# A change to a kernel

A Trainium2 kernel in raw Bass. Each change is traced through the code before it is run; then its result is given, and at the end why.

## The inputs

From the reference program:

~~~python
kernel_name = 'mk_metaformer_d1_conv_nhwc256_r4_3808c6'
~~~

The reference program's inputs, by name, type and shape:

~~~text
x: float32 [4, 32, 32, 64]
L0_conv_ln_g: float32 [64]
L0_conv_ln_b: float32 [64]
L0_conv_in_proj_w: float32 [256, 64]
L0_conv_conv_w: float32 [128, 4]
L0_conv_conv_b: float32 [128]
L0_conv_x_proj_w: float32 [36, 128]
L0_conv_dt_proj_w: float32 [128, 4]
L0_conv_dt_proj_b: float32 [128]
L0_conv_A_log: float32 [128, 16]
L0_conv_D: float32 [128]
L0_conv_out_proj_w: float32 [64, 128]
L0_conv_proj_w: float32 [64, 64]
L0_conv_proj_b: float32 [64]
L0_conv_skip_scale: float32 [1]
L0_ffn_gate_w: float32 [64, 8]
L0_ffn_gate_b: float32 [8]
L0_ffn_w1: float32 [8, 64, 256]
L0_ffn_b1: float32 [8, 256]
L0_ffn_w2: float32 [8, 256, 64]
L0_ffn_b2: float32 [8, 64]
~~~

## The kernel

This version passes the check below. Parts that the changes do not touch are left out, as marked.

~~~python
from contextlib import ExitStack
import concourse.bass as bass
from concourse import mybir
ALU = mybir.AluOpType
ACT = mybir.ActivationFunctionType
AX = mybir.AxisListType.X
F32 = mybir.dt.float32
BF16 = mybir.dt.bfloat16
I32 = mybir.dt.int32
P = 128
B, H, W, C = 4, 32, 32, 64
L = H * W
T = L // P
DI = 2 * C
N = 16
R = 4
TAPS = 4
HALF = 512
E, F = 8, 256
CAP = (B * L * 5 // 4 + E - 1) // E
ET = CAP // P
LN_C_EPS, LN_EPS = 1e-6, 1e-5
R_ONE, R_RES, R_PRB, R_ID, ROW = C, C + 1, 2 * C + 1, 2 * C + 2, 2 * C + 3
# ... lines 24 to 29 stand in the diff
    def __call__(self, ins):
        self.n += 1
        assert self.n <= self.steps
        ins.then_inc(self.sem, 1)
        self.eng.wait_ge(self.sem, self.base + self.n)
    def end(self):
        assert self.n == self.steps, (self.n, self.steps)
def metaformer_layer(nc, x, ln_g, ln_b, in_proj_w, conv_w, conv_b, x_proj_w, dt_proj_w, dt_proj_b, A_log,
                     D, out_proj_w, proj_w, proj_b, skip_scale, gate_w, gate_b, w1, b1, w2, b2, out):
    x_dram = x.rearrange("b h w c -> (b h w) c").rearrange("(b t p) c -> b p t c", b=B, p=P)
# ... lines 40 to 45 stand in the diff
        def sem(name):
            return ctx.enter_context(nc.semaphore(name))
        Bp = ctx.enter_context(nc.psum_tensor("Bp", [P, L], F32))
        Cp = ctx.enter_context(nc.psum_tensor("Cp", [P, L], F32))
        Yp = ctx.enter_context(nc.psum_tensor("Yp", [P, L], F32))
# ... lines 51 to 58 stand in the diff
        revi = sb("revi", [P, T, E], I32)
        ids = sb("ids", [P, B, T], I32)
        resets = sb("resets", [P, E, T + 1])
        mhalf = sb("mhalf", [P, B * T])
        invC = sb("invC", [P, B * T])
# ... lines 64 to 70 left out
        cb = sb("cb", [P, 1])
# ... lines 72 to 89 left out
        b1r = sb("b1r", [2 * E, P])
        b1c = sb("b1c", [P, 2 * E])
        b2s = sb("b2s", [P, E, C])
# ... lines 93 to 118 stand in the diff
        te = sb("te", [P, L])
        dA = sb("dA", [P, 3, L])
# ... lines 121 to 127 stand in the diff
        y2 = sb("y2", [P, T, C])
        bxm = sb("bxm", [P, T, C])
        n2 = sb("n2", [P, T, C + 1])
        bT = sb("bT", [C + 1, L])
        rows = sb("rows", [P, T, ROW])
# ... lines 133 to 137 left out
        before = sb("before", [P, E, T + 1], BF16)
        chosen = sb("chosen", [P, T], I32)
        slot = sb("slot", [P, T], I32)
        fill = sb("fill", [P, ROW])
# ... lines 142 to 160 left out
        h1 = within(prod, 4 * CAP, 2, CAP)
        ye = within(dA, 0, 4, ET, C)
        yo = within(dA, 4 * ET * C, 2, ET, C)
        fin = within(dA, 2 * L, ET, C).bitcast(I32)
        x_first, x_rest = sem("x_first"), sem("x_rest")
# ... lines 166 to 180 stand in the diff
             "b_var3 b_h3 b_tr3 b_h3T b_gate b_ld b_ex b_oh b_pos b_idx b_pool b_dve b_dve2 b_dve3 b_res b_sent l_dve l_var l_rstd").split())
        fill_done = sem("fill_done")
        e_in = [sem(f"e_in{e}") for e in range(E)]
        e_out = [sem(f"e_out{i}") for i in range(2)]
# ... lines 185 to 193 stand in the diff
            return col.unsqueeze(2).broadcast_to([P, col.shape[1], n])
        def first(b):
            return isinstance(b, int) and b == 0
        def last(g):
            return isinstance(g, int) and g == B - 1
        def back_bank(g, stage, q=0):
            if last(g):
                return {"turn": (M1[:, :], M0[:, :])[q], "proj": Bp[:, 0:HALF], "gate": Cp[:, 0:HALF]}[stage]
            return M1[:, :]
        def tiles(psum, n, k=T):
            return psum.rearrange("p (t c) -> p t c", t=k)[:, :, 0:n]
# ... lines 205 to 218 stand in the diff
            for dst, src in ((wi[:, :, :], in_proj_w.rearrange("(h p) c -> p h c", p=P)), (cw[:, :], conv_w),
                             (gcol[:, :], ln_g.unsqueeze(1)), (bcol[:, :], ln_b.unsqueeze(1)),
                             (cb[:, :], conv_b.unsqueeze(1))):
                sp.dma_start(dst, src).then_inc(w_first, 16)
            for dst, src in ((dtb[:, :], dt_proj_b.unsqueeze(1)),
# ... lines 224 to 230 left out
                sp.dma_start(dst, src).then_inc(w_in, 16)
            sp.dma_start(xs_in[:, 1:B], x_dram[1:B].rearrange("b p t c -> p b t c")).then_inc(x_rest, 16)
            for dst, src in ((gw[0:C, :], gate_w), (gw[C:C + 1, :], gate_b.unsqueeze(0)),
                             (w1s[0:C, :, :], w1.rearrange("e c f -> c e f")),
# ... lines 235 to 240 stand in the diff
                             ).then_inc(e_in[e], 16)
        @block.gpsimd
# ... lines 243 to 249 stand in the diff
            po.memset(invC[:, :], 1.0 / C)
            po.memset(zero[:, :], 0)
            po.memset(in_scale[:, :], (1.0 + LN_EPS) / C)
# ... lines 253 to 258 left out
            po.memset(rows[:, :, R_ONE:R_ONE + 1], 1.0)
            po.memset(xnT[:, 0:3], 0.0)
            po.memset(oh[:, :, 0:1], 0.0)
# ... lines 262 to 268 stand in the diff
            po.iota(fill[:, R_ID:R_ID + 1].bitcast(I32), pattern=[[0, 1]], base=NOWHERE,
                    channel_multiplier=0).then_inc(fill_done, 1)
            po.affine_select(out=tri[:, :], in_=tri[:, :], compare_op=ALU.is_gt, fill=0.0, base=0,
# ... lines 272 to 283 stand in the diff
            def rstd(link, s, var_sum, o):
                link(po.tensor_tensor(s[:, o, :], s[:, var_sum, :], invC[:, 0:T], ALU.mult))
                link(po.tensor_tensor(s[:, o + 1, :], s[:, o, :], eps5[:, :], ALU.add))
                link(po.tensor_tensor(s[:, o + 2, :], s[:, o + 1, :], mhalf[:, 0:T], ALU.pow))
            def input_norm(k, b0, b1):
# ... lines 289 to 291 left out
                po.tensor_tensor(fs[:, 1, c], fs[:, 0, c], invC[:, 0:m], ALU.mult).then_inc(n_mean, 1)
                pool.wait_ge(n_mean, k + 1)
                po.tensor_tensor(z, xin, over(fs[:, 1, c], C), ALU.subtract).then_inc(n_xm, 1)
                pool.wait_ge(n_var, k + 1)
                link = Chain(pool, n_rstd, k, 3)
                link(po.tensor_tensor(fs[:, 3, c], fs[:, 2, c], in_scale[:, 0:m], ALU.mult))
                link(po.tensor_tensor(fs[:, 4, c], fs[:, 3, c], in_eps[:, 0:m], ALU.add))
                link(po.tensor_tensor(fs[:, 5, c], fs[:, 4, c], mhalf[:, 0:m], ALU.pow))
# ... lines 300 to 312 stand in the diff
                        pool.wait_ge(f_z, 1)
                        pool.wait_ge(w_fold, 1)
                    po.tensor_tensor(at_tiles(fz, f), at_tiles(fz, f), gskip[:, :].unsqueeze(1).broadcast_to([P, T, C]),
                                     ALU.mult)
                    pool.drain()
                    po.tensor_tensor(at_tiles(skx, f), at_tiles(fz, f), bskip[:, :].unsqueeze(1).broadcast_to([P, T, C]),
                                     ALU.add).then_inc(f_skx, 1)
                if n == 13:
                    pool.wait_ge(f_ln, f + 1)
                    po.tensor_tensor(tabs[:, :], yt_free[:, :], tabs[:, :], ALU.subtract).then_inc(f_less, 1)
                    po.tensor_tensor(trel[:, :], trel[:, :], at(du, f), ALU.add).then_inc(f_high, 1)
            def back(g, n):
# ... lines 325 to 329 left out
                if not last(g) and n in (3, 8):
# ... lines 331 to 335 left out
                    src = (y2[:, :, :], rows[:, :, R_RES:R_RES + C])[k]
                    po.tensor_tensor(bxm[:, :, :], src, over(bs[:, o + 1, :], C), ALU.subtract).then_inc(b_xm, 1)
                    pool.wait_ge(b_xm, 2 * g + k + 1)
                    po.tensor_tensor((n2, rows)[k][:, :, 0:C], bxm[:, :, :], bxm[:, :, :],
                                     ALU.mult).then_inc((b_sq, b_sq3)[k], 1)
                    links[k] = link
                if not last(g) and n in (4, 9):
# ... lines 343 to 348 left out
                    dst = (n2[:, :, 0:C], rows[:, :, 0:C])[k]
                    po.tensor_tensor(dst, bxm[:, :, :], over(bs[:, o + 5, :], C),
                                     ALU.mult).then_inc((b_n2, b_h3)[k], 1)
                if n == 16:
# ... lines 353 to 359 left out
                    po.dma_start(out_dram[bass.ds(g, 1)].rearrange("b p t c -> p (b t) c"),
                                 rows[:, :, R_RES:R_RES + C]).then_inc(b_res, 16)
# ... lines 362 to 364 left out
            input_norm(1, 1, B)
            front(0, 2)
            def step(s, has_front, has_back):
                for n in range(16):
                    if has_back:
# ... lines 370 to 381 stand in the diff
                back(B - 1, n)
            pool.wait_ge(b_res, 16 * B)
            for e in range(E):
                pool.wait_ge(e_yo, e + 1)
                for k in range(ET):
                    po.indirect_dma_start(out_rows, bass.IndirectOffsetOnAxis(
                        ap=xe[e][:, k, R_ID:R_ID + 1].bitcast(I32), axis=0), yo[:, e % 2, k, :], None,
                        bounds_check=B * L - 1, oob_is_err=False).then_inc(e_out[e % 2], 16)
# ... lines 390 to 392 left out
        def _(act):
            ac = nc.scalar
            def act_set():
                ac.preload_act_table_set("natural_log_exp_and_others")
            def front(f, n):
                if n == 0:
                    if first(f):
                        act.wait_ge(w_first, 16 * 5)
                    for q in range(2):
                        act.wait_ge(f_tr, 2 * f + q + 1)
                        ac.activation(xnT[0:C, 3 + q * HALF:3 + (q + 1) * HALF], bank(f, "norm", q)[0:C], ACT.Identity,
                                      bias=bcol[:, :], scale=gcol[:, :])
                        ac.activation(xnT[C:P, 2 + q * HALF:2 + (q + 1) * HALF], bank(f, "norm", q)[0:C],
                                      ACT.Identity, bias=bcol[:, :], scale=gcol[:, :]).then_inc(f_top, 1)
                if first(f):
# ... lines 408 to 415 stand in the diff
                        q = n - 5
                        act.wait_ge(f_mz, q + 1)
                        ins = ac.activation(sz[:, 0, HB[q]], bank(f, "gate", q), ACT.Silu)
                        if q == 1:
                            ins.then_inc(f_gate, 1)
                    if n == 7:
                        act_set()
                else:
# ... lines 424 to 443 stand in the diff
                                  bias=dtb[:, :]).then_inc(f_abs, 1)
                if first(f) and n == 11:
                    act.drain()
                    ac.activation(at(du, f), tabs[:, :], ACT.Exp, scale=-1.0).then_inc(f_exp, 1)
                if first(f) and n == 12:
                    act.wait_ge(f_one, 1)
                    ac.activation(tabs[:, :], bx[:, 0, :], ACT.Ln).then_inc(f_ln, 1)
                    ac.activation(te[:, :], at(du, f), ACT.Square, scale=0.5 ** 0.5).then_inc(f_sq, 1)
                if not first(f) and n in (10, 11):
                    q = n - 10
                    act.wait_ge(f_dt, 2 * f + q + 1)
                    ac.activation(tabs[:, HB[q]], bank(f, "step", q), ACT.Abs, bias=dtb[:, :])
# ... lines 456 to 461 stand in the diff
                if not first(f) and n == 12:
                    act.drain()
# ... lines 464 to 472 stand in the diff
                elif not first(s):
                    act.wait_ge(s_scan, 16 * s - (15 - n) % 3)
                ac.activation(dA[:, n % 3, :], delta[:, :], ACT.Exp, scale=aneg[:, n:n + 1]).then_inc(s_dA, 1)
# ... lines 476 to 487 stand in the diff
                    act.wait_ge((b_tr, b_tr3)[k], 2 * g + q + 1)
                    ac.activation(bT[:, HB[q]], back_bank(g, "turn", q)[0:C + 1], ACT.Copy).then_inc((b_n2T, b_h3T)[k], 1)
                if n == 14:
                    act.wait_ge(b_ld, g + 1)
                    ac.activation(lex[:, :, :], ld[:, :, :], ACT.Exp).then_inc(b_ex, 1)
            ac.preload_act_table(ACT.Silu)
            def input_norm(k, b0, b1):
                act.wait_ge(n_xm, k + 1)
                ac.activation(squares[:, b0 * T:b1 * T, :], fz[:, b0:b1].rearrange("p b t c -> p (b t) c"),
                              ACT.Square).then_inc(n_sq, 1)
            input_norm(0, 0, 1)
            for n in range(8):
                front(0, n)
# ... lines 501 to 507 stand in the diff
                act.wait_ge(f_delta, s + 1)
                decay(s, 0)
                decay(s, 1)
                for n in range(16):
                    scan(s, n)
                    if has_back and n < 10:
                        back(s - 1, n)
                    if has_front:
                        front(s + 1, n)
# ... lines 517 to 523 stand in the diff
                back(B - 1, n)
            def channels(e):
                act.wait_ge(e_tr, e + 1)
                if e >= 2:
                    act.wait_ge(e_up, 2 * (e - 1))
                ac.activation(xT[0:C, e % 2, :], Bp[0:C, 0:CAP], ACT.Copy).then_inc(e_xT, 1)
            channels(0)
            for e in range(E):
# ... lines 532 to 534 left out
                ac.activation(h0[:, e % 2, :], Cp[:, 0:CAP], ACT.Relu, bias=b1c[:, 2 * e:2 * e + 1]).then_inc(e_h0, 1)
                act.wait_ge(e_up, 2 * e + 2)
                ac.activation(h1[:, e % 2, :], Yp[:, 0:CAP], ACT.Relu,
                              bias=b1c[:, 2 * e + 1:2 * e + 2]).then_inc(e_h1, 1)
                if e + 1 < E:
                    channels(e + 1)
        @block.tensor
        def _(pe):
            te_ = nc.tensor
# ... lines 544 to 550 stand in the diff
                te_.transpose(Cp[:, 128:256], taps[:, 2:4, :].rearrange("p k c -> p (k c)"), idn).then_inc(conv_tr, 1)
            def other_weights():
                te_.transpose(Bp[:, 384:416], xbc[:, :], ident[0:2 * N, 0:2 * N])
                te_.transpose(Bp[0:R, 512:640], dtw[:, :], idn)
                te_.transpose(Bp[:, 640:704], wo[:, :], ident[0:C, 0:C])
                te_.transpose(Bp[0:C, 704:768], pw[:, :], ident[0:C, 0:C])
                te_.transpose(Bp[:, 768:784], b1r[:, :], ident[0:2 * E, 0:2 * E]).then_inc(w_tr, 1)
            def weight_products():
                pe.wait_ge(w_ev, 1)
                te_.matmul(Bp[:, 0:P], xdt[:, :], dtwT[:, :], start=True, stop=True)
                te_.matmul(Bp[0:C + 1, 784:784 + C], gfold[:, :], pwT[:, :], start=True, stop=False)
                te_.matmul(Bp[0:C + 1, 784:784 + C], last1[:, :], pb[:, :], start=False, stop=True).then_inc(w_mm, 1)
                pe.wait_ge(w_ready, 1)
# ... lines 564 to 571 stand in the diff
                                                idn)
                        ins.then_inc(f_tr, 1)
                if n in (2, 3):
                    q = n - 2
                    pe.wait_ge(f_top, 2 * f + q + 1)
# ... lines 577 to 580 left out
                    dst = bank(f, "conv", q)
                    te_.matmul(dst, tapA[:, :], xnT[:, q * HALF:(q + 1) * HALF], start=True, stop=False)
                    te_.matmul(dst, tapB[:, :], xnT[:, 2 + q * HALF:2 + (q + 1) * HALF], start=False,
                               stop=True).then_inc(f_mx, 1)
                if n in (4, 5):
                    q = n - 4
                    if not first(f):
# ... lines 588 to 593 stand in the diff
                        pe.wait_ge(f_silu, f + 1)
                    else:
                        if q == 0:
                            pe.wait_ge(f_zr, 2 * f)
# ... lines 598 to 641 stand in the diff
                    for t in range(T):
                        ins = te_.matmul(M0[:, t * C:(t + 1) * C], yt[:, t * P:(t + 1) * P], woT[:, :], start=True,
                                         stop=True)
                    ins.then_inc(b_op, 1)
                if n in (4, 5, 10, 11):
                    k, q = n // 10, (n - 4) % 6
                    if q == 0:
                        pe.wait_ge((b_n2, b_h3)[k], g + 1)
                        pe.wait_ge((b_y2, b_t1)[k], g + 1)
# ... lines 651 to 653 left out
                    src = (n2, rows)[k]
                    for t in range(4):
                        ins = te_.transpose(back_bank(g, "turn", q)[0:C + 1, t * P:(t + 1) * P], src[:, 4 * q + t, 0:C + 1], idn)
                    ins.then_inc((b_tr, b_tr3)[k], 1)
                if n == 6:
                    for t in range(T):
# ... lines 660 to 663 left out
                        ins = te_.matmul(back_bank(g, "proj")[:, t * C:(t + 1) * C], bT[:, t * P:(t + 1) * P], PW[:, :], start=True,
                                         stop=True)
                    ins.then_inc(b_pr, 1)
                if n == 12:
                    pe.wait_ge(late_in, 16 * 5)
                    for t in range(T):
# ... lines 670 to 673 left out
                        ins = te_.matmul(back_bank(g, "gate")[:, t * E:(t + 1) * E], bT[:, t * P:(t + 1) * P], gw[:, :], start=True,
                                         stop=True)
                    ins.then_inc(b_gate, 1)
# ... lines 677 to 683 left out
            for n in range(7):
                front(0, n)
# ... lines 686 to 713 stand in the diff
                        pe.wait_ge(f_top, 2 * s + 3)
# ... lines 715 to 729 stand in the diff
                add_state(B - 1, n)
            for n in range(17):
                back(B - 1, n)
            def turn(e):
# ... lines 734 to 736 left out
                for k in range(ET):
                    ins = te_.transpose(Bp[0:C, k * P:(k + 1) * P], xe[e][:, k, 0:C], idn)
                ins.then_inc(e_tr, 1)
            def up(e):
                pe.wait_ge(e_xT, e + 1)
                for k, dst in enumerate((Cp, Yp)):
                    if e:
                        pe.wait_ge((e_h0, e_h1)[k], e)
                    for c in (slice(0, HALF), slice(HALF, CAP)):
                        ins = te_.matmul(dst[:, c], w1s[:, e, k * P:(k + 1) * P], xT[:, e % 2, c], start=True,
                                         stop=True)
                    ins.then_inc(e_up, 1)
            def down(e):
# ... lines 750 to 753 left out
                for k in range(ET):
                    for i, hid in enumerate((h0, h1)):
                        ins = te_.matmul((M0, M1)[e % 2][:, k * C:(k + 1) * C], hid[:, e % 2, k * P:(k + 1) * P],
                                         w2s[:, e, i, :], start=(i == 0), stop=(i == 1))
                ins.then_inc(e_dn, 1)
            pe.wait_ge(b_idx, B)
# ... lines 760 to 774 left out
        def _(dve):
# ... lines 776 to 783 left out
                ve.reduce_sum(fs[:, 2, c], squares[:, c, :], X).then_inc(n_var, 1)
            def normed_tiles(f):
# ... lines 786 to 798 stand in the diff
                        ve.tensor_tensor(tabs[:, :], bx[:, 1, :], tabs[:, :], ALU.subtract).then_inc(f_less, 1)
                    dve.wait_ge(f_less, f + 1)
                    dve.wait_ge(f_sq, f + 1)
                    ve.tensor_scalar(small[:, :], at(du, f), 2.0 ** -10, None, ALU.is_lt)
                    dve.drain()
                    ve.copy_predicated(tabs[:, :], small[:, :], te[:, :]).then_inc(f_pick, 1)
                if n == 15:
                    dve.wait_ge(f_pick, f + 1)
                    dve.wait_ge(f_high, f + 1)
                    if not first(f):
                        dve.wait_ge(s_dA, 16 * f)
                    ve.tensor_tensor(delta[:, :], trel[:, :], tabs[:, :], ALU.subtract).then_inc(f_delta, 1)
                    dve.wait_ge(f_delta, f + 1)
# ... lines 812 to 834 stand in the diff
                link(ve.tensor_tensor(bxm[:, :, :], src, over(bs[:, o + 1, :], C), ALU.subtract))
                link(ve.tensor_tensor(dst, bxm[:, :, :], bxm[:, :, :], ALU.mult))
                link(ve.reduce_sum(bs[:, o + 2, :], dst, X))
                link.end()
                ve.tensor_scalar(bs[:, o + 4, :], bs[:, o + 2, :], 1.0 / C, LN_EPS, ALU.mult, ALU.add).then_inc(l_var, 1)
                dve.wait_ge(l_rstd, k + 1)
                ve.tensor_tensor(dst, bxm[:, :, :], over(bs[:, o + 5, :], C), ALU.mult).then_inc(done, 1)
            def back(g, n):
                if n == 0:
                    dve.wait_ge(s_sum, 16 * g + 16)
                    ve.scalar_tensor_tensor(yt[:, :], at(u, g), Dcol[:, :], Yp[:, :], ALU.mult,
                                            ALU.add).then_inc(b_yt, 1)
                    dve.wait_ge(b_yt, g + 1)
                    dve.wait_ge(f_gate, g + 1)
                    ve.tensor_tensor(yt[:, :], yt[:, :], at(sz, g), ALU.mult).then_inc(b_yg, 1)
                if n == 2:
                    dve.wait_ge(b_op, g + 1)
                    dve.wait_ge(f_skx, g + 1)
                    ve.tensor_tensor(y2[:, :, :], tiles(M0[:, :], C), at_tiles(skx, g), ALU.add).then_inc(b_y2, 1)
# ... lines 854 to 858 left out
                if not last(g) and n in (3, 8):
                    k = n // 8
                    dve.wait_ge((b_sq, b_sq3)[k], g + 1)
                    ve.reduce_sum(bs[:, 10 * k + 2, :], (n2, rows)[k][:, :, 0:C], X).then_inc((b_var, b_var3)[k], 1)
                if n == 7:
# ... lines 864 to 868 left out
                    ve.tensor_tensor(t1, tiles(back_bank(g, "proj"), C), at_tiles(xs_in, g), ALU.add).then_inc(b_t1, 1)
                    dve.wait_ge(b_t1, g + 1)
# ... lines 871 to 874 left out
                if n == 13:
# ... lines 876 to 879 left out
                    ve.tensor_tensor(ld[:, :, :], lg, over(bs[:, 20, :], E), ALU.subtract).then_inc(b_ld, 1)
# ... lines 881 to 888 left out
                    ve.tensor_tensor_scan(before[:, :, :].rearrange("p e t -> p (e t)"),
                                          resets[:, :, :].rearrange("p e t -> p (e t)"),
                                          oh[:, :, :].rearrange("p e t -> p (e t)"), 0.0, ALU.mult,
                                          ALU.add).then_inc(b_oh, 1)
# ... lines 893 to 895 left out
                if n == 15:
# ... lines 897 to 911 left out
                    ve.tensor_tensor(chosen[:, :], bs[:, 26, :], bs[:, 25, :], ALU.add).then_inc(b_idx, 1)
# ... lines 913 to 916 left out
            for k in range(TAPS):
                ins = ve.tensor_scalar(taps[:, k, :], wi[:, 0, :], cw[:, k:k + 1], None, ALU.mult)
            ins.then_inc(taps_done, 1)
            input_squares(0, one)
            dve.wait_ge(conv_tr, 1)
            for dst, src in ((tapA[:, :], Cp[:, 0:128]), (tapB[:, :], Cp[:, 128:256]), (wzT[:, :], Cp[0:C, 256:384])):
                ins = ve.tensor_copy(dst, src)
# ... lines 924 to 945 stand in the diff
                dve.wait_ge(f_abs, q + 1)
                ve.tensor_scalar(trel[:, HB[q]], bank(0, "step", q), dtb[:, :], 0.0, ALU.add, ALU.max)
            input_squares(1, rest_of_x)
            dve.wait_ge(f_exp, 1)
            ve.tensor_scalar(bx[:, 0, :], at(du, 0), 1.0, None, ALU.add).then_inc(f_one, 1)
            dve.wait_ge(f_one, 1)
# ... lines 952 to 958 stand in the diff
                drive(s, 0)
                if has_front:
                    normed_tiles(s + 1)
                for n in range(16):
                    scan(s, n)
                    if has_back:
                        back(s - 1, n)
                    if has_front:
                        front(s + 1, n)
# ... lines 968 to 974 stand in the diff
                back(B - 1, n)
            ve.memset(xT[C:P, :, :], 0.0).then_inc(e_zero, 1)
            dve.wait_ge(late_in, 16 * 5)
            for e in range(E):
# ... lines 979 to 981 left out
                ve.tensor_tensor(y, tiles((M0, M1)[e % 2][:, 0:ET * C], C, ET),
                                 b2s[:, e, :].unsqueeze(1).broadcast_to([P, ET, C]), ALU.add).then_inc(e_y, 1)
                dve.wait_ge(e_y, e + 1)
                link(ve.tensor_tensor(y, y, xe[e][:, :, R_PRB:R_PRB + 1].broadcast_to([P, ET, C]), ALU.mult))
                ve.tensor_tensor(diff, y, y, ALU.subtract).then_inc(e_diff, 1)
# ... lines 987 to 994 left out
                ve.tensor_tensor(yo[:, e % 2], cl, xe[e][:, :, R_RES:R_RES + C], ALU.add).then_inc(e_yo, 1)
# ... lines 996 to 1019 left out
~~~

## The check

Each version is built for the chip and then run in the instruction-level simulator with its race detector on. The run must end, and the outputs must be finite and agree with the reference within bounds. A version can fail by a data race, a semaphore race, a deadlock, NaN or inf, wrong values, a read of memory that it has not written, or a refusal by the build. The simulator fills memory that was never written with NaN and refuses most reads of bytes that still belong to an earlier tile. The race detector takes semaphore waits and drains, with what follows from them, as order. Queue order serves between TensorE's matmuls and transposes, except in the row-tile case below; on another engine it does not order a compute instruction's write after an earlier compute instruction's read, whatever the distance. It also counts as data races, when nothing orders them, two engines on one PSUM bank and 32-partition quadrant, reads included; two matmuls from different row tiles of one tiling mode into one bank and quadrant; and two Pool instructions in which different Q7 cores both read or both write the same 16 partitions, the cores being counted from each operand's start partition. A wait on an engine's compute instruction covers its earlier compute instructions. Most reads of SBUF or PSUM bytes last written under another tensor's name are refused, padding included.

## Change 1, to the kernel above

~~~diff
--- before.py
+++ after.py
@@ -24,6 +24,7 @@
 NOWHERE = 1 << 20
 SENT = 16 * T
 BC_ALONE = 16
+CSLOTS = 4
 class Chain:
     def __init__(self, eng, sem, turn, steps):
         self.eng, self.sem, self.base, self.steps, self.n = eng, sem, turn * steps, steps, 0
@@ -40,6 +41,7 @@
     out_rows = out.rearrange("b h w c -> (b h w) c")
     out_dram = out_rows.rearrange("(b t p) c -> b p t c", b=B, p=P)
     slots_dram = nc.dram_tensor("slots", (E * CAP, ROW), F32, kind="Internal").ap()
+    c_rows = nc.dram_tensor("c_rows", (B, N, L), F32, kind="Internal").ap()
     with ExitStack() as ctx:
         def sb(name, shape, dt=F32):
             return ctx.enter_context(nc.sbuf_tensor(name, shape, dt))
@@ -51,8 +53,7 @@
         M0 = ctx.enter_context(nc.psum_tensor("M0", [P, HALF], F32))
         M1 = ctx.enter_context(nc.psum_tensor("M1", [P, HALF], F32))
         ident = sb("ident", [P, P])
-        sel1 = sb("sel1", [96, 2 * N], BF16)
-        sel = sb("sel", [96, 2 * N, P], BF16)
+        sel = sb("sel", [P, N, P])
         tri = sb("tri", [P, P], BF16)
         ones = sb("ones", [P, P], BF16)
         revc = sb("revc", [P, T, E])
@@ -93,26 +94,23 @@
         tapA = sb("tapA", [P, P])
         tapB = sb("tapB", [P, P])
         wzT = sb("wzT", [C, P])
-        bcT = sb("bcT", [P, 2 * N])
-        identb = sb("identb", [P, P], BF16)
+        bcT = sb("bcT", [P, 4, 2 * N])
         dtwT = sb("dtwT", [R, P])
         woT = sb("woT", [P, C])
         pwT = sb("pwT", [C, C])
         wdt = sb("wdt", [P, P])
         PW = sb("PW", [C + 1, C])
         xs_in = sb("xs_in", [P, B, T, C])
-        u = sb("u", [P, B, L])
-        sz = sb("sz", [P, B, L])
+        u = sb("u", [P, 2, L])
+        sz = sb("sz", [P, 2, L])
         delta = sb("delta", [P, L])
-        du = sb("du", [P, B, L])
-        parts = sb("parts", [96, B, L], BF16)
+        du = sb("du", [P, 2, L])
+        bcs = sb("bcs", [P, 2, L])
         fs = sb("fs", [P, 6, B * T])
         fz = sb("fz", [P, B, T, C])
         skx = fz
         zt = sb("zt", [P, T, C + 1])
         xnT = sb("xnT", [P, L + 3])
-        rest = sb("rest", [P, T, 2 * N])
-        bc = sb("bc", [P, T, 3, 2 * N], BF16)
         small = sb("small", [P, L], mybir.dt.uint8)
         tabs = sb("tabs", [P, L])
         trel = sb("trel", [P, L])
@@ -121,7 +119,7 @@
         bx = sb("bx", [P, 2, L])
         h = sb("h", [P, 3, L])
         prod = sb("prod", [P, 4, L])
-        csb = sb("csb", [P, 2, L])
+        csb = sb("csb", [P, CSLOTS, L])
         yt = sb("yt", [P, L])
         yt_free = yt
         bs = sb("bs", [P, 28, T])
@@ -166,15 +164,15 @@
         w_first, w_in, late_in = sem("w_first"), sem("w_in"), sem("late_in")
         pool_const, pool_init = sem("pool_const"), sem("pool_init")
         sel_done, taps_done = sem("sel_done"), sem("taps_done")
+        c_stored = sem("c_stored")
+        c_in = [sem(f"c_in{i}") for i in range(CSLOTS)]
         conv_tr, conv_ev, w_fold, w_tr, w_ev, w_mm, w_ready, aneg_done, a_exp = map(
             sem, "conv_tr conv_ev w_fold w_tr w_ev w_mm w_ready aneg_done a_exp".split())
         n_sum, n_mean, n_xm, n_sq, n_var, n_rstd, n_z = map(sem, "n_sum n_mean n_xm n_sq n_var n_rstd n_z".split())
-        (f_z, f_tr, f_top, f_mx, f_xcr, f_mz, f_zr, f_silu, f_gate, f_skx, f_bc, f_hi, f_rest, f_mid, f_lo, f_btr,
-         f_parts, f_dt, f_am, f_abs, f_exp, f_one, f_ln, f_sq, f_less, f_high, f_pick, f_delta, f_du) = map(sem, (
-             "f_z f_tr f_top f_mx f_xcr f_mz f_zr f_silu f_gate f_skx f_bc f_hi f_rest f_mid f_lo f_btr "
-             "f_parts f_dt f_am f_abs f_exp f_one f_ln f_sq f_less f_high f_pick f_delta f_du").split())
-        s_B, s_mul, s_dA, s_scan, s_C, s_ccp, s_pD, s_pP, s_sum = map(sem, (
-            "s_B s_mul s_dA s_scan s_C s_ccp s_pD s_pP s_sum").split())
+        (f_z, f_tr, f_top, f_mx, f_xcr, f_mz, f_zr, f_silu, f_gate, f_skx, f_bc, f_row, f_dt, f_am, f_abs, f_exp, f_one, f_ln, f_sq, f_less, f_high, f_pick, f_delta, f_du) = map(sem, (
+             "f_z f_tr f_top f_mx f_xcr f_mz f_zr f_silu f_gate f_skx f_bc f_row "
+             "f_dt f_am f_abs f_exp f_one f_ln f_sq f_less f_high f_pick f_delta f_du").split())
+        s_B, s_mul, s_dA, s_scan, s_pP, s_sum = map(sem, "s_B s_mul s_dA s_scan s_pP s_sum".split())
         (b_yt, b_yg, b_op, b_y2, b_sum, b_xm, b_sq, b_var, b_n2, b_tr, b_n2T, b_pr, b_t1, b_sum3, b_sq3,
          b_var3, b_h3, b_tr3, b_h3T, b_gate, b_ld, b_ex, b_oh, b_pos, b_idx, b_pool, b_dve, b_dve2, b_dve3, b_res, b_sent, l_dve, l_var, l_rstd) = map(sem, (
              "b_yt b_yg b_op b_y2 b_sum b_xm b_sq b_var b_n2 b_tr b_n2T b_pr b_t1 b_sum3 b_sq3 "
@@ -185,9 +183,9 @@
         e_zero, e_tr, e_xT, e_up, e_h0, e_h1, e_dn, e_y, e_yo, e_dve, e_diff = map(sem, (
             "e_zero e_tr e_xT e_up e_h0 e_h1 e_dn e_y e_yo e_dve e_diff").split())
         def at(buf, b):
-            return buf[:, bass.ds(b, 1), :].rearrange("p b l -> p (b l)")
+            return buf[:, b % 2, :]
         def at_half(buf, b, q):
-            return buf[:, bass.ds(b, 1), q * HALF:(q + 1) * HALF].rearrange("p b l -> p (b l)")
+            return buf[:, b % 2, q * HALF:(q + 1) * HALF]
         def at_tiles(buf, b):
             return buf[:, bass.ds(b, 1), :, :].rearrange("p b t c -> p (b t) c")
         def over(col, n):
@@ -205,14 +203,13 @@
         HB = [slice(0, HALF), slice(HALF, L)]
         def bank(f, stage, q):
             if stage == "rows" or stage == "norm":
-                return {"norm": (M0, M1), "rows": (M1,)}[stage][q][:, :]
+                return {"norm": (M0, M1), "rows": (M1, M0 if first(f) else M1)}[stage][q][:, :]
             if not first(f):
                 return (M1 if (stage, q) == ("conv", 0) else M0)[:, :]
             return {"conv": Yp, "gate": Cp, "step": Yp}[stage][:, HB[q]]
-        def rows_psum(f):
-            return bank(f, "rows", 0)[:, 0:T * 2 * N].rearrange("p (t r) -> p t r", t=T)
+        def spread_bank(n):
+            return (Bp, Cp)[n % 2][:, :]
         block = ctx.enter_context(nc.Block())
-        M0b = M0[:, :].bitcast(BF16)
         @block.sync
         def _(sp):
             sp.dma_start(xs_in[:, 0], x_dram[0]).then_inc(x_first, 16)
@@ -235,6 +232,20 @@
                              (w2s[:, :, :, :], w2.rearrange("e (h f) c -> f e h c", h=2)),
                              (b2s[:, :, :], b2.unsqueeze(0).broadcast_to([P, E, C]))):
                 sp.dma_start(dst, src).then_inc(late_in, 16)
+            def store_rows(s):
+                sp.wait_ge(f_row, 2 * s + 2)
+                sp.dma_start(c_rows[s], bcs[N:2 * N, s % 2, :]).then_inc(c_stored, 16)
+            store_rows(0)
+            for s in range(B):
+                sp.wait_ge(c_stored, 16 * (s + 1))
+                for n in range(N):
+                    k = N * s + n
+                    if k >= CSLOTS:
+                        sp.wait_ge(s_pP, k - CSLOTS + 1)
+                    sp.dma_start(csb[:, k % CSLOTS, :], c_rows[s, n:n + 1, :].broadcast_to([P, L])
+                                 ).then_inc(c_in[k % CSLOTS], 16)
+                    if n == 13 and s + 1 < B:
+                        store_rows(s + 1)
             sp.wait_ge(b_sent, 16 + SENT * B)
             for e in range(E):
                 sp.dma_start(xe[e], slots_dram[e * CAP:(e + 1) * CAP, :].rearrange("(k p) r -> p k r", p=P)
@@ -243,7 +254,6 @@
         def _(pool):
             po = nc.gpsimd
             po.memset(ident[:, :], 0.0).then_inc(pool_init, 1)
-            po.memset(sel1[:, :], 0.0).then_inc(pool_init, 1)
             po.memset(tri[:, :], 1.0).then_inc(pool_init, 1)
             po.memset(ones[:, :], 1.0)
             po.memset(mhalf[:, :], -0.5)
@@ -262,7 +272,7 @@
             po.memset(fill[:, :], 0.0).then_inc(fill_done, 1)
             po.iota(revi[:, :, :], pattern=[[0, T], [-1, E]], base=E, channel_multiplier=0)
             po.iota(ids[:, :, :], pattern=[[L, B], [P, T]], base=0, channel_multiplier=1).then_inc(pool_init, 1)
-            pool.wait_ge(pool_init, 4)
+            pool.wait_ge(pool_init, 3)
             pool.wait_ge(fill_done, 1)
             po.affine_select(out=ident[:, :], in_=ident[:, :], compare_op=ALU.not_equal, fill=1.0, base=0,
                              pattern=[[-1, P]], channel_multiplier=1)
@@ -272,12 +282,8 @@
                              pattern=[[1, P]], channel_multiplier=-1)
             po.memset(resets[:, :, 0:1], 0.0)
             po.memset(last1[:, C:C + 1], 1.0)
-            for k in range(3):
-                po.affine_select(out=sel1[:, :], in_=sel1[:, :], compare_op=ALU.not_equal, fill=1.0, base=-32 * k,
-                                 pattern=[[-1, 2 * N]], channel_multiplier=1).then_inc(pool_const, 1)
-                pool.wait_ge(pool_const, k + 1)
             po.tensor_copy(revc[:, :, :], revi[:, :, :]).then_inc(pool_const, 1)
-            pool.wait_ge(pool_const, 4)
+            pool.wait_ge(pool_const, 1)
             pool.wait_ge(fill_done, 2)
             po.dma_start(slots_dram.rearrange("(k p) r -> p k r", p=P),
                          fill[:, :].unsqueeze(1).broadcast_to([P, E * ET, ROW])).then_inc(b_sent, 16)
@@ -300,13 +306,12 @@
                 link.end()
                 po.tensor_tensor(z, z, over(fs[:, 5, c], C), ALU.mult).then_inc(n_z, 1)
             def scan(s, n):
-                j = n // 2
-                pool.wait_ge(s_ccp, 8 * s + j + 1)
-                pool.wait_ge(s_scan, 16 * s + n + 1)
-                if not (first(s) and j < 2):
-                    pool.wait_ge(s_sum, 16 * s + n - 3)
-                po.tensor_tensor(prod[:, 2 + j % 2, :], h[:, 1 + j % 2, :], csb[:, j % 2, :],
-                                 ALU.mult).then_inc(s_pP, 1)
+                k = N * s + n
+                pool.wait_ge(c_in[k % CSLOTS], 16 * (k // CSLOTS + 1))
+                pool.wait_ge(s_scan, k + 1)
+                if k >= 4:
+                    pool.wait_ge(s_sum, k - 3)
+                po.tensor_tensor(prod[:, k % 4, :], h[:, k % 3, :], csb[:, k % CSLOTS, :], ALU.mult).then_inc(s_pP, 1)
             def front(f, n):
                 if n == 2:
                     if first(f):
@@ -370,12 +375,11 @@
                         back(s - 1, n)
                     if has_front:
                         front(s + 1, n)
-                    if n % 2:
-                        scan(s, n)
+                    scan(s, n)
                 if has_back:
                     back(s - 1, 16)
             step(0, True, False)
-            with pool.Fori(1, B - 1) as s:
+            for s in range(1, B - 1):
                 step(s, True, True)
             step(B - 1, False, True)
             for n in range(17):
@@ -408,8 +412,7 @@
                     if n in (3, 4):
                         q = n - 3
                         act.wait_ge(f_mx, q + 1)
-                        ac.activation(u[:, 0, HB[q]], bank(f, "conv", q), ACT.Silu, bias=cb[:, :])
-                        ins = ac.activation(yt_free[:, HB[q]], bank(f, "conv", q), ACT.Silu, bias=cb[:, :])
+                        ins = ac.activation(u[:, 0, HB[q]], bank(f, "conv", q), ACT.Silu, bias=cb[:, :])
                         if q == 1:
                             ins.then_inc(f_silu, 1)
                     if n in (5, 6):
@@ -424,20 +427,26 @@
                     if n in (3, 4):
                         q = n - 3
                         act.wait_ge(f_mx, 2 * f + q + 1)
+                        if f >= 2:
+                            act.wait_ge(b_yt, f - 1)
                         ac.activation(at_half(u, f, q), bank(f, "conv", q), ACT.Identity, bias=cb[:, :]).then_inc(f_xcr, 1)
                     if n in (5, 6):
                         q = n - 5
                         act.wait_ge(f_mz, 2 * f + q + 1)
+                        if f >= 2:
+                            act.wait_ge(b_yg, f - 1)
                         ac.activation(at_half(sz, f, q), M0[:, :], ACT.Copy).then_inc(f_zr, 1)
                     if n == 7:
                         act.drain()
-                        ac.activation(yt_free[:, :], at(u, f), ACT.Silu)
                         ac.activation(at(u, f), at(u, f), ACT.Silu).then_inc(f_silu, 1)
                         ac.activation(at(sz, f), at(sz, f), ACT.Silu).then_inc(f_gate, 1)
                         act_set()
-                if n == (BC_ALONE if first(f) else 9):
-                    act.wait_ge(f_bc, f + 1)
-                    ac.activation(bc[:, :, 0, :], rows_psum(f), ACT.Copy).then_inc(f_hi, 1)
+                for q in range(2):
+                    if n == (BC_ALONE if first(f) else 9 + q):
+                        act.wait_ge(f_bc, 2 * f + q + 1)
+                        if f >= 2 and q == 0:
+                            act.wait_ge(c_stored, 16 * (f - 1))
+                        ac.activation(bcs[:, f % 2, HB[q]], bank(f, "rows", q), ACT.Copy).then_inc(f_row, 1)
                 if first(f) and n in (10, 11):
                     act.wait_ge(f_dt, n - 9)
                     ac.activation(tabs[:, HB[n - 10]], bank(f, "step", n - 10), ACT.Abs,
@@ -456,6 +465,8 @@
                     ac.activation(trel[:, HB[q]], bank(f, "step", q), ACT.Relu, bias=dtb[:, :]).then_inc(f_am, 1)
                 if not first(f) and n == 11:
                     act.drain()
+                    if f >= 2:
+                        act.wait_ge(s_mul, 16 * (f - 1))
                     ac.activation(at(du, f), tabs[:, :], ACT.Exp, scale=-1.0)
                     act.drain()
                     ac.activation(yt_free[:, :], at(du, f), ACT.Copy, bias=1.0)
@@ -464,9 +475,6 @@
                     ac.activation(tabs[:, :], yt_free[:, :], ACT.Ln)
                     ac.activation(yt_free[:, :], yt_free[:, :], ACT.Copy, bias=-1.0).then_inc(f_ln, 1)
                     ac.activation(te[:, :], at(du, f), ACT.Square, scale=0.5 ** 0.5).then_inc(f_sq, 1)
-                if n == 13:
-                    act.wait_ge(f_btr, f + 1)
-                    ac.activation(at(parts, f), M0b[0:96, :], ACT.Copy).then_inc(f_parts, 1)
             def decay(s, n):
                 if n >= 3:
                     act.wait_ge(s_scan, 16 * s + n - 2)
@@ -476,12 +484,6 @@
             def scan(s, n):
                 if n + 2 < 16:
                     decay(s, n + 2)
-                if n % 2:
-                    j = n // 2
-                    act.wait_ge(s_C, 16 * s + n + 1)
-                    if not (first(s) and j < 2):
-                        act.wait_ge(s_pP, 8 * s + j - 1)
-                    ac.activation(csb[:, j % 2, :], Cp[:, :], ACT.Copy).then_inc(s_ccp, 1)
             def back(g, n):
                 if n in (5, 6, 10, 11):
                     k, q = n // 10, (n - 5) % 5
@@ -501,7 +503,7 @@
             act.wait_ge(w_in, 16 * 13)
             ac.activation(aneg[:, :], alog[:, :], ACT.Exp).then_inc(a_exp, 1)
             input_norm(1, 1, B)
-            for n in (10, 11, BC_ALONE, 12, 13):
+            for n in (10, 11, BC_ALONE, 12):
                 front(0, n)
             act.wait_ge(aneg_done, 1)
             def step(s, has_front, has_back):
@@ -517,7 +519,7 @@
                     if has_back and n >= 10:
                         back(s - 1, n)
             step(0, True, False)
-            with act.Fori(1, B - 1) as s:
+            for s in range(1, B - 1):
                 step(s, True, True)
             step(B - 1, False, True)
             for n in range(17):
@@ -544,7 +546,7 @@
             idn = ident[:, :]
             def conv_weights():
                 pe.wait_ge(w_first, 16 * 5)
-                pe.wait_ge(pool_const, 4)
+                pe.wait_ge(pool_const, 1)
                 te_.transpose(Cp[0:C, 256:384], wi[:, 1, :], idn)
                 pe.wait_ge(taps_done, 1)
                 te_.transpose(Cp[:, 0:128], taps[:, 0:2, :].rearrange("p k c -> p (k c)"), idn)
@@ -564,8 +566,9 @@
             def front(f, n):
                 if n == 0:
                     pe.wait_ge(f_z, f + 1)
-                    if not first(f):
-                        pe.wait_ge(f_parts, f)
+                    pe.wait_ge(f_row, 2 * f)
+                    if f >= 2:
+                        pe.wait_ge(f_am, 2 * f - 2)
                     for q in range(2):
                         for t in range(4):
                             ins = te_.transpose(bank(f, "norm", q)[0:C + 1, t * P:(t + 1) * P], zt[:, 4 * q + t, :],
@@ -588,6 +591,16 @@
                         pe.wait_ge((f_xcr, f_zr)[q], 2 * f - q)
                     te_.matmul(bank(f, "gate", q), wzT[:, :], xnT[0:C, 3 + q * HALF:3 + (q + 1) * HALF], start=True,
                                stop=True).then_inc(f_mz, 1)
+                if n in (8, 9) and not (first(f) and n == 9):
+                    for q in ((0, 1) if first(f) else (n - 8,)):
+                        if q == 0:
+                            pe.wait_ge(f_silu, f + 1)
+                            if f >= 2:
+                                pe.wait_ge(b_t1, f - 1)
+                        elif not first(f):
+                            pe.wait_ge(f_row, 2 * f + 1)
+                        te_.matmul(bank(f, "rows", q), bcT[:, :, :].rearrange("p k r -> p (k r)"), at_half(u, f, q),
+                                   start=True, stop=True).then_inc(f_bc, 1)
                 if n in (9, 10):
                     q = n - 9
                     if first(f):
@@ -598,44 +611,20 @@
                         else:
                             pe.wait_ge(f_am, 2 * f - 1)
                     te_.matmul(bank(f, "step", q), wdt[:, :], at_half(u, f, q), start=True, stop=True).then_inc(f_dt, 1)
-                if n == 8:
-                    pe.wait_ge(f_silu, f + 1)
-                    if not (isinstance(f, int) and f <= 1):
-                        pe.wait_ge(b_t1, f - 1)
-                    for t in range(T):
-                        ins = te_.matmul(bank(f, "rows", 0)[:, t * 2 * N:(t + 1) * 2 * N], yt_free[:, t * P:(t + 1) * P], bcT[:, :],
-                                         start=True, stop=True)
-                    ins.then_inc(f_bc, 1)
-                if n == 12:
-                    pe.wait_ge(f_lo, f + 1)
-                    if not first(f):
-                        pe.wait_ge(f_am, 2 * f)
-                    for t in range(T):
-                        ins = te_.transpose(M0b[0:96, t * P:(t + 1) * P],
-                                            bc[:, t, :, :].rearrange("p k r -> p (k r)"), identb[:, :])
-                    ins.then_inc(f_btr, 1)
-            def spread(dst, row, s, done):
+            def spread(s, n):
+                if s or n >= 2:
+                    pe.wait_ge(s_scan, 16 * s + n - 1)
                 for q in range(2):
-                    ins = te_.matmul(dst[:, HB[q]], sel[:, row, :], at_half(parts, s, q), start=True, stop=True)
-                ins.then_inc(done, 1)
+                    ins = te_.matmul(spread_bank(n)[:, HB[q]], sel[:, n, :], bcs[:, s % 2, HB[q]], start=True, stop=True)
+                ins.then_inc(s_B, 1)
             def add_state(s, n):
-                j = n // 2
-                pe.wait_ge((s_pD, s_pP)[n % 2], 8 * s + j + 1)
+                pe.wait_ge(s_pP, 16 * s + n + 1)
                 if n == 0 and not first(s):
                     pe.wait_ge(b_yt, s)
                 for q in range(2):
-                    ins = te_.matmul(Yp[:, HB[q]], idn, prod[:, 2 * (n % 2) + j % 2, HB[q]], start=(n == 0),
+                    ins = te_.matmul(Yp[:, HB[q]], idn, prod[:, (16 * s + n) % 4, HB[q]], start=(n == 0),
                                      stop=(n == 15), skip_group_check=True)
                 ins.then_inc(s_sum, 1)
-            def spread_B(s, n):
-                pe.wait_ge(s_mul, 16 * s + n)
-                spread(Bp, n, s, s_B)
-            def spreads(s, n):
-                if n + 2 < 16:
-                    spread_B(s, n + 2)
-                if n + 1 < 16:
-                    pe.wait_ge((s_pD, s_ccp)[n % 2], 8 * s + n // 2 + 1)
-                    spread(Cp, N + n + 1, s, s_C)
             def back(g, n):
                 if n == 1:
                     pe.wait_ge(b_yg, g + 1)
@@ -686,28 +675,18 @@
             pe.wait_ge(w_fold, 1)
             other_weights()
             weight_products()
-            for n in (9, 10, 8, 12):
+            for n in (9, 10, 8):
                 front(0, n)
             pe.wait_ge(sel_done, 1)
-            sums = [[], [0], []] + [[n - 2] for n in range(3, 16)]
             def step(s, has_front, has_back):
-                pe.wait_ge(f_parts, s + 1)
-                if has_back:
-                    pe.wait_ge(s_mul, 16 * s)
-                spread(Bp, 0, s, s_B)
-                if has_back:
-                    pe.wait_ge(s_ccp, 8 * s)
-                spread(Cp, N, s, s_C)
+                pe.wait_ge(f_row, 2 * s + 2)
+                spread(s, 0)
                 if has_back:
                     add_state(s - 1, 14)
-                spread_B(s, 1)
+                spread(s, 1)
                 if has_back:
                     add_state(s - 1, 15)
                 for n in range(16):
-                    for m in sums[n]:
-                        add_state(s, m)
-                    if n in (4, 6):
-                        spreads(s, n)
                     if has_front:
                         front(s + 1, n)
                     if has_front and n == 1:
@@ -715,15 +694,17 @@
                     if has_front and n == 4:
                         pe.wait_ge(f_xcr, 2 * s + 1)
                     if has_front and n == 10:
-                        pe.wait_ge(f_rest, s + 2)
+                        pe.wait_ge(f_row, 2 * s + 4)
                     if has_back:
                         back(s - 1, n)
-                    if n not in (4, 6):
-                        spreads(s, n)
+                    if n + 2 < 16:
+                        spread(s, n + 2)
+                    if 1 <= n < 15:
+                        add_state(s, n - 1)
                 if has_back:
                     back(s - 1, 16)
             step(0, True, False)
-            with pe.Fori(1, B - 1) as s:
+            for s in range(1, B - 1):
                 step(s, True, True)
             step(B - 1, False, True)
             for n in range(14, 16):
@@ -786,13 +767,6 @@
                 dve.wait_ge(n_z, 1 if first(f) else 2)
                 ve.tensor_copy(zt[:, :, 0:C], at_tiles(fz, f)).then_inc(f_z, 1)
             def front(f, n):
-                if n == 9:
-                    dve.wait_ge(f_hi, f + 1)
-                    ve.tensor_tensor(rest[:, :, :], rows_psum(f), bc[:, :, 0, :], ALU.subtract).then_inc(f_rest, 1)
-                    dve.wait_ge(f_rest, f + 1)
-                    ve.tensor_copy(bc[:, :, 1, :], rest[:, :, :]).then_inc(f_mid, 1)
-                    dve.wait_ge(f_mid, f + 1)
-                    ve.tensor_tensor(bc[:, :, 2, :], rest[:, :, :], bc[:, :, 1, :], ALU.subtract).then_inc(f_lo, 1)
                 if n == 14:
                     if first(f):
                         dve.wait_ge(f_ln, 1)
@@ -812,23 +786,17 @@
                     ve.tensor_tensor(at(du, f), delta[:, :], at(u, f), ALU.mult).then_inc(f_du, 1)
             def drive(s, n):
                 dve.wait_ge(s_B, 16 * s + n + 1)
-                ve.tensor_tensor(bx[:, n % 2, :], Bp[:, :], at(du, s), ALU.mult).then_inc(s_mul, 1)
+                ve.tensor_tensor(spread_bank(n), spread_bank(n), at(du, s), ALU.mult).then_inc(s_mul, 1)
             def scan(s, n):
-                j, own = n // 2, n % 2 == 0
-                hb = h[:, 0 if own else 1 + j % 2, :]
-                if not own and not (first(s) and j < 2):
-                    dve.wait_ge(s_pP, 8 * s + j - 1)
-                dve.wait_ge(s_mul, 16 * s + n + 1)
-                dve.wait_ge(s_dA, 16 * s + n + 1)
-                ve.tensor_tensor_scan(hb, dA[:, n % 3, :], bx[:, n % 2, :], 0.0, ALU.mult, ALU.add).then_inc(s_scan, 1)
+                k = N * s + n
+                if k >= 3:
+                    dve.wait_ge(s_pP, k - 2)
+                dve.wait_ge(s_mul, k + 1)
+                dve.wait_ge(s_dA, k + 1)
+                ve.tensor_tensor_scan(h[:, k % 3, :], dA[:, n % 3, :], spread_bank(n), 0.0, ALU.mult,
+                                      ALU.add).then_inc(s_scan, 1)
                 if n + 1 < 16:
                     drive(s, n + 1)
-                if own:
-                    dve.wait_ge(s_scan, 16 * s + n + 1)
-                    dve.wait_ge(s_C, 16 * s + n + 1)
-                    if not (first(s) and j < 2):
-                        dve.wait_ge(s_sum, 16 * s + n - 3)
-                    ve.tensor_tensor(prod[:, j % 2, :], Cp[:, :], hb, ALU.mult).then_inc(s_pD, 1)
             def last_norm(k, src, dst, done):
                 link, o = Chain(dve, l_dve, k, 4), 10 * k
                 link(ve.tensor_scalar(bs[:, o + 1, :], bs[:, o, :], 1.0 / C, None, ALU.mult))
@@ -924,22 +892,21 @@
             ins.then_inc(conv_ev, 1)
             normed_tiles(0)
             dve.wait_ge(w_in, 16 * 13)
-            dve.wait_ge(pool_const, 4)
+            dve.wait_ge(pool_const, 1)
             ve.tensor_scalar(gfold[:, 0:C], ident[0:C, 0:C], gcol[:, :], None, ALU.mult)
             ve.tensor_copy(gfold[:, C:C + 1], bcol[:, :])
-            ve.tensor_copy(identb[:, :], ident[:, :])
             ve.tensor_scalar(gskip[:, :], gskip[:, :], skcol[:, :], None, ALU.mult)
             ve.tensor_scalar(bskip[:, :], bskip[:, :], skcol[:, :], None, ALU.mult).then_inc(w_fold, 1)
             input_sum(1, rest_of_x)
             dve.wait_ge(w_tr, 1)
-            for dst, src in ((bcT[:, :], Bp[:, 384:416]), (dtwT[:, :], Bp[0:R, 512:640]), (woT[:, :], Bp[:, 640:704]),
+            for dst, src in ((bcT[:, :, :], Bp[:, 384:416].unsqueeze(1).broadcast_to([P, 4, 2 * N])), (dtwT[:, :], Bp[0:R, 512:640]), (woT[:, :], Bp[:, 640:704]),
                              (pwT[:, :], Bp[0:C, 704:768]), (b1c[:, :], Bp[:, 768:784])):
                 ins = ve.tensor_copy(dst, src)
             ins.then_inc(w_ev, 1)
             dve.wait_ge(w_mm, 1)
             ve.tensor_copy(wdt[:, :], Bp[:, 0:P])
             ve.tensor_copy(PW[:, :], Bp[0:C + 1, 784:784 + C]).then_inc(w_ready, 1)
-            ve.tensor_copy(sel[:, :, :], sel1[:, :].unsqueeze(2).broadcast_to([96, 2 * N, P])).then_inc(sel_done, 1)
+            ve.tensor_copy(sel[:, :, :], ident[:, 0:N].unsqueeze(2).broadcast_to([P, N, P])).then_inc(sel_done, 1)
             dve.wait_ge(a_exp, 1)
             ve.tensor_scalar(aneg[:, :], aneg[:, :], -1.0, None, ALU.mult).then_inc(aneg_done, 1)
             for q in range(2):
@@ -952,7 +919,7 @@
             ve.tensor_scalar(bx[:, 1, :], bx[:, 0, :], -1.0, None, ALU.add)
             ve.tensor_tensor(trel[:, :], trel[:, :], at(du, 0), ALU.add).then_inc(f_high, 1)
             dve.wait_ge(f_high, 1)
-            for n in (9, 14, 15):
+            for n in (14, 15):
                 front(0, n)
             def step(s, has_front, has_back):
                 dve.wait_ge(f_du, s + 1)
@@ -968,7 +935,7 @@
                 if has_back:
                     back(s - 1, 16)
             step(0, True, False)
-            with dve.Fori(1, B - 1) as s:
+            for s in range(1, B - 1):
                 step(s, True, True)
             step(B - 1, False, True)
             for n in range(17):
~~~

### Trace

**Step 1. Hunks in order.**
- `CSLOTS = 4`; new DRAM tensor `c_rows` (B, N, L) F32.
- `sel1` and `identb` go; `sel` becomes F32 [P, N, P]; `bcT` becomes [P, 4, 2N]; `u`, `sz`, `du` drop to two slots; `parts`, `rest`, `bc` go; `bcs` [P, 2, L] is new; `csb` grows to 4 slots.
- Semaphores: `c_stored`, `c_in[4]`, `f_row` added; f_hi..f_parts, `s_C`, `s_ccp`, `s_pD` removed.
- `at` and `at_half` use `b % 2`; "rows" uses M1/M0 for frame 0, else M1; `spread_bank` alternates Bp and Cp.
- SP stores C rows to DRAM and broadcasts them into `csb`.
- Pool: constants, and every `prod` multiply. ACT: WAR waits, `bcs` copy, no `csb` copy. PE: rows matmul, `spread`, `add_state` order. DVE: product in place in PSUM, h[k % 3].
- Every `Fori` becomes a Python loop.

**Step 2. Space.** `u`, `sz`, `du` free 3 × 8192 B; `rest`, `bc`, `identb`, `sel1` free 2880 B; `csb` adds 8192 B and `bcT` 384 B; `sel` stays 8192 B, and `bcs` replaces `parts` at 8192 B. The net is a shrink of about 18 KiB. PSUM is unchanged.

**Step 3. Constants.** `pool_init` is raised by the `ident` and `tri` memsets and the `ids` iota: 3, and the wait is 3. `pool_const` is raised only by the `revc` copy: 1, with printed waits at 1. That copy is later than the `affine_select` on `ident`, so a wait on it covers `ident`. `sel` is copied from `ident[:, 0:N]` by DVE after its `pool_const` wait, and PE waits `sel_done`. sel[p, n, :] is 1 only at p = n.

**Step 4. Rows.** `bcT` holds four copies of the 32 columns, so the matmul yields 128 rows: 0..15 B, 16..31 C, then repeats. All 128 rows of `bcs` are written, so the K=128 `spread` meets no NaN. Row n is B's. SP stores `bcs[N:2 * N, ...]`, which is C. Shapes [16, L] match.

**Step 5. DRAM path.** Is `c_rows` read before it lands? `sp.wait_ge(c_stored, 16 * (s + 1))` precedes each frame's loads. Can two stores blend in the count? Store s+1 is issued only after that full wait, so no. Per slot, load k waits `s_pP` k-3, meaning Pool finished k-4, and Pool had waited `c_in` for that load. For k=0..3 there is no wait; k=4 waits 1; k=63 waits 60. One DMA per `c_in` is in flight.

**Step 6. SP order.** `store_rows(s+1)` sits before loads 14 and 15. Could its `f_row` wait depend on them? `f_row` 2s+4 comes from ACT front(s+1, 10). ACT has by then waited for scan 9 (`decay(s, 12)`, s_scan 16s+10). Scan 9 needs Pool product 6. PE front 9 comes after `add_state(s, 7)`. Nothing there needs load 14, so there is no cycle.

**Step 7. `bcs` reuse.** ACT writes frame f over f-2. SP's read is closed by `c_stored` 16(f-1): f=2 waits 16, f=3 waits 32. PE's spreads of f-2 are earlier than its `f_bc` matmul, which ACT waits.

**Step 8. Two-slot buffers.** u: frame f-2 is last read by DVE back(f-2, 0), whose `b_yt` is f-1, exactly the wait; PE readers precede `f_mx`. sz: `b_yg` f-1. du: the drives of f-2 end at `s_mul` 16(f-1), again the wait. Frame 1 uses fresh slots. In step 1 DVE back(0, 0) needs `add_state(0, 15)`, issued before PE's loop, so ACT front(2, 3) is reached.

**Step 9. Bp and Cp.** `spread(s, n)` waits s_scan 16s+n-1, which is scan n-2 on the same bank pair. s=1, n=0 waits 15 (scan 14, Bp); n=1 waits 16 (scan 15, Cp). Frame 0, n=0: Bp's last DVE read precedes `w_ready`. n=1: the Silu reads of Cp precede `f_row` 2 on ACT. DVE's product has one PSUM input and a 4-byte PSUM output; the Trainium skill's PSUM page allows both. The scan waits `s_mul`. ACT no longer touches these banks in the steps. `start=True` overwrites DVE's data on the next spread.

**Step 10. h and prod.** DVE scan k waits s_pP k-2, Pool product k-3, the prior user of h[k % 3]; at k=3 that is 1, at k=63 it is 61. Pool waits s_sum k-3, which is add_state k-4. PE reads `prod[(16s+n) % 4]`, the slot Pool wrote. Adds 0..13 run at n=1..14, and 14, 15 at the next step or after the loop: none is lost.

**Step 11. M0 and M1.** Frame 0 writes rows to M1 and M0, and front(1, 0) waits `f_row` 2. For f≥2, n=8 waits `b_t1` f-1 before M1, q=1 waits `f_row` 2f+1, and back's turn at n=10 waits `f_row` 2s+4. With the n=12 block its `f_am` 2f wait has gone. Who writes M0 next in a printed line? front(f+1, 0) waits `f_am` 2(f+1)-2 = 2f. In step 3 there is no front, and back(2, 1) writes M0 after `b_yg` 3. DVE reached that through `f_du` 4, whose chain includes `f_high`; Pool raised it after `f_ln`, an ACT instruction behind the second Relu. Order holds. DVE reads of M1 by back(s-2) are covered by `f_z`, a later DVE copy.

**Step 12. Removed waits on DVE.** `f_hi` also ordered the Silu of `u` before the `du` product. It is now ordered by `f_sq` from ACT n=12, later than n=7. `yt_free` is no longer written at n=7; its write at n=11 follows `f_mx`, a PE instruction behind the read of `yt` by back n=1. Its last Pool reader precedes `f_delta`, which ACT waits.

**Step 13. Cycles.** Pool scan k is last in its turn. PE turn n needs Pool product n-1, while Pool's back 4 needs DVE back 3, which needs spread 4 from PE turn 2. Of Pool turn 4, PE turn 4 needs back 4 only. PE turn 9 needs ACT front 9, which needs scan 8, fed by spread 8 at PE turn 6. At the boundary, product (s, 2) needs add 14 of s-1, issued between spreads 0 and 1. No loop closes.

**Step 14. Unprinted.** The lines defining `within`, `xe` and `squares` are left out, so aliasing onto `u`, `sz`, `du`, `csb` or a removed buffer cannot be judged. The target of the position matmul is also unseen.

**Step 15. Weighing.** No printed line gives a fault. The riskiest new access is the broadcast DMA into `csb`, closed by `sp.wait_ge(s_pP, k - CSLOTS + 1)` and Pool's `c_in` wait; the next is DVE's in-place PSUM product, closed by the `s_scan` wait in `spread`. The forecast is a pass, with the unseen aliases as the remaining doubt.

Verdict before the run: it passes the check (chance of passing: 80 in 100).

### Result

The version failed with a data race.

~~~text
PsumBankConflict: PSUM bank conflict (core 0): PE WRITE(M1) and the earlier Activation READ(M1) both use PSUM bank 7, partitions 0-31, and nothing orders them: the earlier instruction is Activation instruction #25 and engine PE is only synchronized with Activation instructions through #23.
Prior Instruction I-872 : ACT Activation out=[dt.float32@xnT_set+66242:[[1027, 64], [1, 512]]] in=[dt.float32@M1_set:[[512, 64], [1, 512]], dt.float32@bcol_set:[[1, 64], [1, 1]], dt.float32@gcol_set:[[1, 64], [1, 1]], 0] func=ActivationFunctionType.Identity  update:S[f_top]++1
Current Instruction I-1285 :  PE Matmult wait:S[f_top]>=3 out=[dt.float32@M1_set:[[512, 128], [1, 512]]] in=[dt.float32@xnT_set:[[1027, 128], [1, 512]], dt.float32@tapA_set:[[128, 128], [1, 128]]] start_tensor_calc=True stop_tensor_calc=False tile_size=(128, 128) tile_position=(0, 0) 
~~~

## Trying a fix

The matmul waiting `S[f_top]>=3` is front(1, 2): `bank(f, "conv", q)` is M1 for q = 0, and `2 * f + q + 1` is 3. Activation instruction #25 reads M1 as the norm bank's second half and is the one that raises `f_top` to 4; PE knows Activation only through #23, the first half. Before the change, `spreads(s, 1)` waited `s_ccp` 8s+1, raised by ACT's scan(s, 1) behind both halves of front(s+1, 0). Deleting `s_ccp` removed that order; the new `s_scan` and `s_pP` waits reach back only to older decays. PE must wait for both halves before front(s+1, 2). The existing turn-1 wait `pe.wait_ge(f_top, 2 * s + 3)` is the place, since frame 0's conv uses Yp and needs nothing.

~~~diff
--- before.py
+++ after.py
@@ -691,5 +691,5 @@
                         front(s + 1, n)
                     if has_front and n == 1:
-                        pe.wait_ge(f_top, 2 * s + 3)
+                        pe.wait_ge(f_top, 2 * s + 4)
                     if has_front and n == 4:
                         pe.wait_ge(f_xcr, 2 * s + 1)
~~~

Count 2s+4 is the second norm half of frame s+1, so front(s+1, 2) writes M1 after its last ACT read. Both transposes were issued in PE turn 0 and ACT reaches front(s+1, 0) without needing PE turn 1, so no cycle arises. The other printed M0 and M1 writes have waits of their own: `f_xcr`, `f_zr`, `f_row`, `f_am`, `b_t1`. The remaining doubt is a left-out line that also leaned on `s_ccp`, or an unseen alias. Chance of passing: 79 in 100.

The patched version passed the check.

The pass confirms that the higher `f_top` count closes the M1 race; the patched version was not run on a chip. The wait also stands before `back(s - 1, 1)`, whose M0 write needs only the first half, so that overlap goes; a wait inside `front` would be tighter. "The other printed M0 and M1 writes have waits of their own" claims too much: those of turns 3, 5, 6, 11 and 12 and of `down` rest on left-out lines. At turn 3 the conv matmul writes M0, which DVE reads in `back(s - 1, 2)`, and no printed wait orders the two.

## Why change 1 failed

The rule is one engine at a time on a PSUM bank and 32-partition quadrant, from the check and the Trainium skill's PSUM page. Before the change the order came as a side effect of a wait meant for the `csb` copy. The same gap stood in steps 1 and 2 by the printed lines. On a chip the overlap is a collision, and conv results could replace values that ACT has not read.

The trace in hindsight. Step 11 went wrong. It followed M0 and M1 through the rows, step, turn and output matmuls, but never set "norm" half 1 against ("conv", 0), both M1 outside frame 0. Putting `(M1 if (stage, q) == ("conv", 0) else M0)` beside `pe.wait_ge(f_top, 2 * f + q + 1)` shows a count one short of the last M1 read.

Step 12 listed removed waits for DVE, though step 11 had caught one removed PE wait, `f_am` 2f. The deleted `pe.wait_ge((s_pD, s_ccp)[n % 2], 8 * s + n // 2 + 1)` was never visited. Asking what else the ACT copy behind it covered would have shown the gap, as the `s_scan` numbers of step 9 reach only decays issued before the turn. Step 15's claim that no printed line gives a fault is therefore false. The counts in steps 2, 6 and 9 hold on recount.

To carry over. When a change removes a wait, list the earlier instructions of the signalling engine which that wait also covered. Then check, for every buffer or PSUM bank shared between stages, that a wait which stays reaches the last access by another engine, through that access's own count or a later one.
